# A change to a kernel

A Trainium2 kernel in raw Bass. Each change is traced through the code before it is run; then its result is given, and at the end why.

## The inputs

From the reference program:

~~~python
kernel_name = 'mk_adaln_d1_jaxref_r8_86e2e6'
~~~

The reference program's inputs, by name, type and shape:

~~~text
L0_attn_x: float32 [8, 256, 128]
L0_attn_time_decay: float32 [128]
L0_attn_time_first: float32 [128]
L0_attn_time_shift: float32 [1, 1, 128]
L0_attn_Wk: float32 [128, 128]
L0_attn_Wv: float32 [128, 128]
L0_attn_Wr: float32 [128, 128]
L0_attn_Wck: float32 [128, 512]
L0_attn_Wcv: float32 [512, 128]
L0_attn_Wcr: float32 [128, 128]
L0_attn_ln1_g: float32 [128]
L0_attn_ln1_b: float32 [128]
L0_attn_ln2_g: float32 [128]
L0_attn_ln2_b: float32 [128]
L0_ffn_w_gate: float32 [128, 8]
L0_ffn_w1: float32 [8, 128, 256]
L0_ffn_w3: float32 [8, 128, 256]
L0_ffn_w2: float32 [8, 256, 128]
L0_c: float32 [8, 128]
L0_wmod: float32 [128, 768]
~~~

## The kernel

This version passes the check below. Parts that the changes do not touch are left out, as marked.

~~~python
from contextlib import ExitStack
from itertools import chain
import concourse.bass as bass
from concourse import mybir
F32 = mybir.dt.float32
I32 = mybir.dt.int32
U32 = mybir.dt.uint32
ALU = mybir.AluOpType
ACT = mybir.ActivationFunctionType
AX_X = mybir.AxisListType.X
RMAX = bass.bass_isa.ReduceOp.max
P = 128
LN_EPS = 1e-5
# ... lines 14 to 19 stand in the diff
    def __init__(self, sem, names):
        self.sem, self.per = sem, len(names)
        self.at = {n: i + 1 for i, n in enumerate(names)}
        self.now = 0
    def value(self, group, name):
        return group * self.per + self.at[name]
    def step(self, name):
        assert self.at[name] == self.now % self.per + 1, name
        self.now += 1
        return 1
def first(g):
    return isinstance(g, int) and g == 0
def adaln_rwkv_moe(nc, x, time_decay, time_first, time_shift, Wk, Wv, Wr, Wck, Wcv, Wcr,
                   ln1_g, ln1_b, ln2_g, ln2_b, w_gate, w1, w3, w2, c, wmod, out):
    B, T, C = x.shape
    E, _, HID = w1.shape
    assert C == P and P % B == 0
    TS = P // B
    NT = T // TS
    GT = 2
    NG = NT // GT
    GS = GT * TS
    GN = GT * P
    N = B * T
    QT = 4
    NQ = NT // QT
    QN = QT * P
    FM = Wck.shape[1] // P
    HM = HID // P
    SLOTS = 2 * E
    LATE = 3
    FIRST_FULL = 4
    TURNS = NG + 3
    RP = 4
    with ExitStack() as ctx:
# ... lines 55 to 58 left out
        def sem(name):
            return ctx.enter_context(nc.semaphore(name))
        def steps(name, names):
            return Steps(sem(name), names)
# ... lines 63 to 65 left out
        K = sb("K", [P, N])
        V = sb("V", [P, N])
        SR = sb("SR", [P, N])
        Q = sb("Q", [P, N + B])
        YS = sb("YS", [P, N])
# ... lines 71 to 91 left out
        UE = sb("UE", [P, 2])
# ... lines 93 to 106 left out
        FLAG = sb("FLAG", [P, 1], I32)
        REC = sb("REC", [P, 2, GS + 1, 6, B])
        RQ, RG, RR_, RBB, RU, RINV = range(6)
# ... lines 110 to 120 left out
        YY = sb("YY", [P, GN])
        AA = sb("AA", [P, GS + 1, B])
# ... lines 123 to 143 left out
        WT = sb("WT", [P, GT, E])
        WE = sb("WE", [P, GT, E])
        SL = sb("SL", [P, 2, HM * GN])
        H3V = sb("H3V", [P, 2, GN])
        HT = sb("HT", [P, 2, HM, GN])
# ... lines 149 to 159 left out
        sT = sb("sT", [P, 9, B])
        sL = sb("sL", [P, B])
        pH1 = [pb("pH1a"), pb("pH1b")]
# ... lines 163 to 170 left out
        pool_const = steps("pool_const", ["zero", "ident", "rest"])
        mod_act = steps("mod_act", ["silu", "ct"])
        mod_pe = steps("mod_pe", ["ct", "first", "rest"])
        mod_dve = steps("mod_dve", ["sa", "ca", "rest", "cb", "sign", "abs", "size", "gate"])
        ln_dve = steps("ln_dve", [(n, i) for n in ("st", "ag") for i in range(QT)] + ["eps"]
                       + [(n, i) for n in ("scaled", "h") for i in range(QT)])
        ln2_dve = steps("ln2_dve", [(n, i) for n in ("st", "ag") for i in range(QT)] + ["eps"]
                        + [("n", i) for i in range(QT)])
        ln_pool, ln2_pool = steps("ln_pool", ["rs"]), steps("ln2_pool", ["rs"])
        ln_pe = steps("ln_pe", ["t", "k", "v", "r"])
        ln_act = steps("ln_act", ["hs", "k", "abs_k", "v", "r"])
        shift_set = sem("shift_set")
        dk_dve = steps("dk_dve", ["dk", "clip"])
        dk_pool = steps("dk_pool", ["dk", "clip"])
        kmax_dve = steps("kmax_dve", [("km", q) for q in range(NQ)] + ["wu", "um", "max", "flag"])
        u_act = steps("u_act", ["u", "iu"])
        q_act = steps("q_act", ["first"] + [("q", q) for q in range(NQ)])
        kmax_all = sem("kmax_all")
        wkv = steps("wkv", [("rb", 0), "q", ("u", 0), ("inv", 0), "carry", ("g", 0)]
# ... lines 190 to 196 stand in the diff
        a_dve = steps("a_dve", ["x1", ("st", 0), ("st", 1), ("ag", 0), ("ag", 1), "eps", ("n", 0), ("n", 1)])
        g_dve = steps("g_dve", ["t1", "xa", ("st3", 0), ("st3", 1), ("ag3", 0), ("ag3", 1), "eps3",
                                ("n3", 0), ("n3", 1), ("h3", 0), ("h3", 1),
                                "lg", ("mx", 0), ("mx", 1), ("ix", 0), ("ix", 1), "df", "ixf", "p1", "p2",
                                ("w", 0, 0), ("w", 0, 1), ("w", 1, 0), ("w", 1, 1), "wt"])
        a_pool = steps("a_pool", ["rs"])
        g_pool = steps("g_pool", ["xg", "xr", "rs3"])
        a_act = steps("a_act", ["carry", "hs2", "rr", "re0", "sq0", "re1", "sq1"])
# ... lines 205 to 214 stand in the diff
        slow_dve, slow_act, slow_copy = sem("slow_dve"), sem("slow_act"), sem("slow_copy")
        x_tok = x.rearrange("b (j s) c -> s b j c", s=TS)
        out_tok = out.rearrange("b (j s) c -> s b j c", s=TS)
        def row(v):
            return v.rearrange("(p o) -> p o", o=1)
        def difference_cols(q):
            return max(GN + B, q * QN - B), (q + 1) * QN - B
        def last_part(g):
            return min(NQ - 1, -(-((g + 1) * GN + 2 * B) // QN) - 1) if isinstance(g, int) else NQ - 1
        def cols(g, n=GN):
            return bass.ds(g * n, n)
        def ranks(g):
            return bass.ds(g * GT, GT)
        def groups(t):
            def group(g):
                return g if not isinstance(g, int) or 0 <= g < NG else None
            return group(t), group(t - 1), group(t - 2), group(t - 3)
        def expert(t, j):
            _, _, gate, late = groups(t)
            return (late, E - LATE + j) if j < LATE else (gate, j - LATE)
        def ahead(t, j):
            _, _, gate, _ = groups(t)
            return expert(t, j + 1) if j + 1 < E else (gate, E - LATE)
        def tile3(ap):
            return ap.rearrange("p (t b) -> p t b", b=B)
        block = ctx.enter_context(nc.Block())
        @block.sync
        def _(sp):
            for n in range(QT):
                sp.dma_start(X[:, n, :], x_tok[:, :, n, :]).then_inc(x_first, 16)
            for i, v in enumerate((row(time_decay), row(time_first), row(ln1_g), row(ln1_b), row(ln2_g), row(ln2_b),
# ... lines 246 to 252 left out
            with sp.Fori(0, NG) as g:
# ... lines 254 to 259 left out
        def _(pool):
# ... lines 261 to 264 left out
            for e in range(E):
                pool.memset(IOTA[:, e:e + 1], float(e))
            pool.memset(Q[:, N - B:], 1.0)
# ... lines 268 to 277 left out
            def differences(q):
                c0, c1 = difference_cols(q)
                pool.wait_ge(ln_act.sem, ln_act.value(q, "k"))
                pool.tensor_tensor(YS[:, c0:c1], K[:, c0:c1], K[:, c0 + B:c1 + B], ALU.subtract) \
                    .then_inc(dk_pool.sem, dk_pool.step("dk"))
                pool.wait_ge(dk_pool.sem, dk_pool.value(q, "dk"))
                pool.tensor_scalar(YS[:, c0:c1], YS[:, c0:c1], -2.0 * K_SAFE, 2.0 * K_SAFE, ALU.max, ALU.min) \
                    .then_inc(dk_pool.sem, dk_pool.step("clip"))
            deviations(0)
            for q in range(NQ):
                deviations2(q)
                if q + 1 < NQ:
# ... lines 290 to 294 left out
            differences(NQ - 1)
            def y_part(g):
                if not first(g):
                    pool.wait_ge(y_dve.sem, y_dve.value(g - 1, "y"))
                pool.wait_ge(ln_act.sem, ln_act.value(0 if first(g) else NQ - 1, "v"))
                pool.wait_ge(y_dve.sem, y_dve.value(g, "e2"))
                pool.tensor_tensor(F2V[:], F2[:], tile3(V[:, cols(g)]), ALU.mult).then_inc(y_pool.sem, y_pool.step("f2v"))
                pool.tensor_tensor(E2V[:], E2[:], tile3(V[:, cols(g)]), ALU.mult).then_inc(y_pool.sem, y_pool.step("e2v"))
                pool.wait_ge(y_dve.sem, y_dve.value(g, "eb"))
                pool.tensor_tensor(DEN[:], EB[:], E2[:], ALU.add).then_inc(y_pool.sem, y_pool.step("den"))
            def y_numerator(g):
                pool.wait_ge(y_dve.sem, y_dve.value(g, ("aa", B - 1)))
                pool.tensor_tensor(EAA[:], E1[:], AA[:, 0:GS, :], ALU.mult).then_inc(y_pool.sem, y_pool.step("ea"))
                pool.wait_ge(y_pool.sem, y_pool.value(g, "ea"))
                pool.tensor_tensor(NUM[:], EAA[:], E2V[:], ALU.add).then_inc(y_pool.sem, y_pool.step("num"))
            def hidden_half(g, e):
                if e >= 2:
# ... lines 312 to 320 stand in the diff
            def a_residual(g):
                pool.wait_ge(g_dve.sem, g_dve.value(g, "xa"))
                pool.tensor_tensor(XG[:], XA[:], gate_rows(0), ALU.mult).then_inc(g_pool.sem, g_pool.step("xg"))
                pool.wait_ge(g_pool.sem, g_pool.value(g, "xg"))
                pool.tensor_tensor(X[:, ranks(g), :], XG[:], X[:, ranks(g), :], ALU.add).then_inc(g_pool.sem, g_pool.step("xr"))
# ... lines 326 to 328 left out
            def accumulate(g, e):
                pool.wait_ge(w_act.sem, w_act.value(g, (e, GT - 1)))
                if e == 1:
                    if not first(g):
# ... lines 333 to 337 left out
            def finish(g):
                pool.wait_ge(e_pool.sem, e_pool.value(g, f"a{E - 1}"))
                pool.tensor_tensor(OG[:], ACC[:], gate_rows(1), ALU.mult).then_inc(e_pool.sem, e_pool.step("og"))
                pool.wait_ge(e_pool.sem, e_pool.value(g, "og"))
                if not first(g):
                    pool.wait_ge(stored, g * (16 * GT))
                pool.tensor_tensor(OUT[:], OG[:], X[:, ranks(g), :], ALU.add).then_inc(e_pool.sem, e_pool.step("out"))
# ... lines 345 to 354 stand in the diff
                    if slot == 6 and att is not None:
                        a_ln2(att)
                    if slot % 2 == 1 and g is not None and e > 0:
                        accumulate(g, e)
                    if slot == 4 and att is not None:
                        y_numerator(att)
                    if slot == 2 * LATE and late is not None:
                        finish(late)
                    if slot == 12 and att is not None:
                        a_residual(att)
                    if slot == 15 and att is not None:
# ... lines 366 to 368 left out
            with pool.Fori(FIRST_FULL, NG) as t:
                turn(t)
            for t in range(NG, TURNS):
                turn(t)
        @block.scalar
        def _(act):
# ... lines 375 to 384 left out
            act.activation(CSW[:], zero[0:B, 0:1], ACT.Silu).then_inc(warm, 1)
            act.wait_ge(c_in, 16)
            act.activation(CS[:], CB[:], ACT.Silu).then_inc(mod_act.sem, mod_act.step("silu"))
# ... lines 388 to 392 left out
            act.activation(UE[:, 0:1], u_v, ACT.Exp).then_inc(u_act.sem, u_act.step("u"))
            act.activation(UE[:, 1:2], u_v, ACT.Exp, scale=-1.0).then_inc(u_act.sem, u_act.step("iu"))
            def first_stage(q):
                act.wait_ge(ln_pe.sem, ln_pe.value(q, "t"))
                act.activation(HSh[:, bass.ds(q * QN + B, QN)], pA[:], ACT.Identity, bias=b1_v,
                                           scale=g1_v).then_inc(ln_act.sem, ln_act.step("hs"))
                act.wait_ge(ln_pe.sem, ln_pe.value(q, "k"))
                act.copy(K[:, cols(q, QN)], pH1[0][:]).then_inc(ln_act.sem, ln_act.step("k"))
                if q == 0:
                    act.wait_ge(dk_dve.sem, dk_dve.value(0, "clip"))
                    act.activation(Q[:, 0:GN + B], YS[:, 0:GN + B], ACT.Exp, bias=w_v).then_inc(q_act.sem, q_act.step("first"))
                act.activation(H3T[:, cols(q, QN)], pH1[0][:], ACT.Abs).then_inc(ln_act.sem, ln_act.step("abs_k"))
                act.wait_ge(ln_pe.sem, ln_pe.value(q, "v"))
                act.copy(V[:, cols(q, QN)], pH3[0][:]).then_inc(ln_act.sem, ln_act.step("v"))
                act.wait_ge(ln_pe.sem, ln_pe.value(q, "r"))
                act.activation(SR[:, cols(q, QN)], pH1[1][:], ACT.Tanh, scale=0.5).then_inc(ln_act.sem, ln_act.step("r"))
            def exponentials(q):
                c0, c1 = difference_cols(q)
                act.wait_ge(dk_pool.sem, dk_pool.value(q, "clip"))
                act.activation(Q[:, c0:c1], YS[:, c0:c1], ACT.Exp, bias=w_v).then_inc(q_act.sem, q_act.step(("q", q)))
            for q in range(NQ):
# ... lines 414 to 416 left out
            exponentials(NQ - 1)
            act.wait_ge(kmax_dve.sem, kmax_dve.value(0, "flag"))
            outside = act.value_load(FLAG[0:1, 0:1])
            with act.If(outside > 0):
# ... lines 421 to 425 left out
            def a_hs2(g):
                if not first(g):
                    act.wait_ge(a_pe.sem, a_pe.value(g - 1, "kk1"))
                    act.copy(HS2[:, 0:B], HS2[:, GN:GN + B]).then_inc(a_act.sem, a_act.step("carry"))
                    act.wait_ge(a_act.sem, a_act.value(g, "carry"))
                else:
                    act.activation(HS2[:, 0:B], zero[:, 0:B], ACT.Identity, bias=sh_v) \
                        .then_inc(a_act.sem, a_act.step("carry"))
                act.wait_ge(a_pe.sem, a_pe.value(g, "t_x2"))
                act.activation(HS2[:, B:B + GN], pA[:, 0:GN], ACT.Identity, bias=b2_v, scale=g2_v).then_inc(a_act.sem, a_act.step("hs2"))
            def a_mix(g, i):
                if i == 0:
                    if not first(g):
                        act.wait_ge(g_dve.sem, g_dve.value(g - 1, "t1"))
                    act.wait_ge(a_pe.sem, a_pe.value(g, "rr"))
                    act.activation(RRT[:], pA[:, 0:GN], ACT.Tanh, scale=0.5).then_inc(a_act.sem, a_act.step("rr"))
                half = slice(i * FM * GN // 2, (i + 1) * FM * GN // 2)
                act.wait_ge(a_pe.sem, a_pe.value(g, f"kk{i}"))
                act.activation(KR[:, half], (pB, pC)[i][:], ACT.Relu).then_inc(a_act.sem, a_act.step(f"re{i}"))
                act.wait_ge(a_act.sem, a_act.value(g, f"re{i}"))
                kq = KQ[:, i * FM // 2:(i + 1) * FM // 2, :].rearrange("p m n -> p (m n)")
                act.activation(kq, KR[:, half], ACT.Square).then_inc(a_act.sem, a_act.step(f"sq{i}"))
            def a_h3(g):
                act.wait_ge(g_pe.sem, g_pe.value(g, "t_h3"))
                act.copy(H3S[:], pB[:, 0:GN]).then_inc(g_act.sem, g_act.step("h3s"))
                act.copy(H3T[:, cols(g)], pB[:, 0:GN]).then_inc(g_act.sem, g_act.step("h3t"))
            def a_gate(g):
                act.wait_ge(g_dve.sem, g_dve.value(g, "df"))
# ... lines 454 to 467 stand in the diff
                elif not first(g):
                    act.wait_ge(e_pool.sem, e_pool.value(g - 1, f"a{E - 2 + e}"))
                act.wait_ge(p_pe.sem, p_pe.value(g, e))
                if e == 0:
                    act.wait_ge(we_dve.sem, we_dve.value(g, "we"))
# ... lines 473 to 475 left out
            def turn(t):
                _, att, gate, late = groups(t)
                for slot in range(SLOTS):
                    if slot == 3 and gate is not None:
                        a_h3(gate)
                    if slot == 6 and gate is not None:
                        a_gate(gate)
                    if slot == 7 and att is not None:
                        a_hs2(att)
                    g, e = expert(t, slot // 2) if slot % 2 else ahead(t, slot // 2)
                    if g is not None:
                        if slot % 2:
                            weigh(g, e)
                        else:
                            silu(g, e)
                    if slot in (8, 9) and att is not None:
# ... lines 492 to 494 left out
            with act.Fori(FIRST_FULL, NG) as t:
                turn(t)
            for t in range(NG, TURNS):
                turn(t)
        @block.vector
        def _(dve):
            def wait_apart(semaphore, value):
                dve.wait_ge(semaphore, value)
                if not isinstance(value, int):
                    dve.sem_inc(passed, 1)
            def modulation():
                dve.wait_ge(mod_pe.sem, mod_pe.value(0, "first"))
# ... lines 507 to 510 left out
            def rest_of_modulation():
# ... lines 512 to 517 left out
                dve.tensor_scalar(GSG[:], gates, 0.0, 2.0, ALU.is_ge, ALU.mult).then_inc(mod_dve.sem, mod_dve.step("sign"))
                dve.scalar_tensor_tensor(GAB[:], gates, -1.0, gates, ALU.mult, ALU.max).then_inc(mod_dve.sem, mod_dve.step("abs"))
# ... lines 520 to 522 left out
                dve.scalar_tensor_tensor(GAB[:], GSG[:], -1.0, GAB[:], ALU.add, ALU.mult).then_inc(mod_dve.sem, mod_dve.step("gate"))
# ... lines 524 to 537 left out
            def stats(q):
                yield from part_stats(q, 0, lambda n: X[:, q * QT + n, :], ln_dve)
            def modulated(q):
                dve.wait_ge(ln_dve.sem, ln_dve.value(q, "eps"))
                for n in range(QT):
                    dve.scalar_tensor_tensor(XN[:, n, :], X[:, q * QT + n, :], MV[:, 0, n, 0:1], MOD[:, 1, :],
                                             ALU.subtract, ALU.mult).then_inc(ln_dve.sem, ln_dve.step(("scaled", n)))
                    yield
                dve.wait_ge(ln_pool.sem, ln_pool.value(q, "rs"))
                for n in range(QT):
                    dve.wait_ge(ln_dve.sem, ln_dve.value(q, ("scaled", n)))
                    dve.scalar_tensor_tensor(H[:, q * QT + n, :], XN[:, n, :], RS[:, 0, n:n + 1], MOD[:, 0, :],
                                             ALU.mult, ALU.add).then_inc(ln_dve.sem, ln_dve.step(("h", n)))
                    yield
                yield from part_stats(q, 1, lambda n: H[:, q * QT + n, :], ln2_dve)
            def normed(q):
                dve.wait_ge(ln2_pool.sem, ln2_pool.value(q, "rs"))
                if not first(q):
                    dve.wait_ge(ln_pe.sem, ln_pe.value(q - 1, "t"))
                for n in range(QT):
                    dve.tensor_scalar(HN[:, n, :], H[:, q * QT + n, :], MV[:, 1, n, 0:1], RS[:, 1, n:n + 1],
                                      ALU.subtract, ALU.mult).then_inc(ln2_dve.sem, ln2_dve.step(("n", n)))
                    yield
            def first_difference():
                dve.wait_ge(ln_act.sem, ln_act.value(0, "k"))
                dve.tensor_tensor(YS[:, 0:GN + B], K[:, 0:GN + B], K[:, B:GN + 2 * B], ALU.subtract) \
                    .then_inc(dk_dve.sem, dk_dve.step("dk"))
                dve.wait_ge(dk_dve.sem, dk_dve.value(0, "dk"))
                dve.tensor_scalar(YS[:, 0:GN + B], YS[:, 0:GN + B], -2.0 * K_SAFE, 2.0 * K_SAFE, ALU.max, ALU.min) \
                    .then_inc(dk_dve.sem, dk_dve.step("clip"))
            def largest_k(q):
                dve.wait_ge(ln_act.sem, ln_act.value(q, "abs_k"))
# ... lines 570 to 572 left out
            def range_check():
                dve.scalar_tensor_tensor(VA[:], VEC[:, 0:2], -1.0, VEC[:, 0:2], ALU.mult, ALU.max) \
# ... lines 575 to 577 left out
                dve.tensor_scalar(KM[:, NQ:NQ + 2], VA[:], K_SAFE / W_SAFE, None, ALU.mult) \
                    .then_inc(kmax_dve.sem, kmax_dve.step("um"))
                yield
                dve.wait_ge(kmax_dve.sem, kmax_dve.value(0, "um"))
                dve.tensor_reduce(KMM[:], KM[:], AX_X, ALU.max).then_inc(kmax_dve.sem, kmax_dve.step("max"))
                yield
            def choose_path():
# ... lines 585 to 592 stand in the diff
                yield from stats(1)
                for q in range(1, NQ):
                    yield from modulated(q)
                    if q + 1 < NQ:
                        yield from stats(q + 1)
                    yield from largest_k(q - 1)
                    yield from normed(q)
            dve.memset(REC[:, 0, 0, :, :], 0.0).then_inc(wkv_start.sem, wkv_start.step("z"))
            dve.memset(AA[:, 0, :], 0.0).then_inc(wkv_start.sem, wkv_start.step("aa"))
            dve.wait_ge(wkv_start.sem, wkv_start.value(0, "z"))
            dve.memset(REC[:, 0, 0, RG, :], 1.0).then_inc(wkv_start.sem, wkv_start.step("g"))
            dve.memset(REC[:, 0, 0, RBB, :], 1.0).then_inc(wkv_start.sem, wkv_start.step("bb"))
            dve.memset(REC[:, 0, 0, RINV, :], 1e30).then_inc(wkv_start.sem, wkv_start.step("inv"))
            def wkv_steps(g, half, s0, s1, side):
                for s in range(s0, s1):
                    if s > 0 or first(g):
                        was, now = REC[:, half, s], REC[:, half, s + 1]
                    else:
                        was, now = REC[:, 1 - half, GS], REC[:, half, 1]
                    if s > 0:
                        dve.wait_ge(wkv.sem, wkv.value(g, ("g", s - 1)))
                    elif first(g):
                        dve.wait_ge(wkv_start.sem, wkv_start.value(0, "q"))
                    else:
                        dve.wait_ge(wkv.sem, wkv.value(g - 1, ("g", GS - 1)))
                    u2 = was[:, RU:RU + 1, :].broadcast_to((P, 2, B))
                    dve.scalar_tensor_tensor(now[:, RR_:RBB + 1, :], u2, 1.0, was[:, RQ:RG + 1, :],
                                             ALU.add, ALU.mult).then_inc(wkv.sem, wkv.step(("rb", s)))
                    if s == 0:
                        dve.wait_ge(q_act.sem, q_act.value(0, "first" if first(g) else ("q", last_part(g))))
                        dve.tensor_copy(REC[:, half, 1:, RQ, :], tile3(Q[:, bass.ds(g * GN + B, GN)])) \
# ... lines 624 to 627 left out
                    dve.scalar_tensor_tensor(now[:, RU, :], now[:, RR_, :], R_CAP, now[:, RBB, :],
                                             ALU.min, ALU.mult).then_inc(wkv.sem, wkv.step(("u", s)))
                    dve.reciprocal(now[:, RINV, :], now[:, RR_, :]).then_inc(wkv.sem, wkv.step(("inv", s)))
                    if s == 0:
                        last = REC[:, 0 if first(g) else 1 - half, 0 if first(g) else GS, RG:]
                        dve.tensor_copy(REC[:, half, 0, RG:], last).then_inc(wkv.sem, wkv.step("carry"))
# ... lines 634 to 636 left out
                    dve.tensor_scalar(now[:, RG, :], now[:, RINV, :], 1.0 / R_CAP, 1.0,
                                      ALU.max, ALU.min).then_inc(wkv.sem, wkv.step(("g", s)))
                    next(side, None)
            def y_records(g, half):
                before, r_inv = REC[:, half, 0:GS, RR_, :], REC[:, half, 0:GS, RINV, :]
                if first(g):
                    dve.wait_ge(u_act.sem, u_act.value(0, "iu"))
                else:
                    dve.wait_ge(y_pool.sem, y_pool.value(g - 1, "num"))
                dve.wait_ge(wkv.sem, wkv.value(g, ("g", GS - 1)))
                dve.tensor_scalar(F1[:], before, 1.0, None, ALU.min).then_inc(y_dve.sem, y_dve.step("f1"))
                yield
                dve.tensor_scalar(F2[:], r_inv, 1.0, None, ALU.min).then_inc(y_dve.sem, y_dve.step("f2"))
                yield
                dve.tensor_scalar(E1[:], before, UE[:, 1:2], 1.0, ALU.mult, ALU.min).then_inc(y_dve.sem, y_dve.step("e1"))
                yield
                dve.tensor_scalar(E2[:], r_inv, UE[:, 0:1], 1.0, ALU.mult, ALU.min).then_inc(y_dve.sem, y_dve.step("e2"))
                yield
                dve.wait_ge(y_dve.sem, y_dve.value(g, "e1"))
                dve.tensor_tensor(EB[:], E1[:], REC[:, half, 0:GS, RBB, :], ALU.mult).then_inc(y_dve.sem, y_dve.step("eb"))
                yield
            def y_scan(g):
                if first(g):
                    dve.wait_ge(wkv_start.sem, wkv_start.value(0, "aa"))
                else:
                    dve.wait_ge(y_dve.sem, y_dve.value(g - 1, "carry"))
                dve.wait_ge(y_pool.sem, y_pool.value(g, "f2v"))
                for b in range(B):
                    dve.tensor_tensor_scan(AA[:, 1:, b], F1[:, :, b], F2V[:, :, b], AA[:, 0, b:b + 1],
                                           ALU.mult, ALU.add).then_inc(y_dve.sem, y_dve.step(("aa", b)))
                    yield
            def y_reciprocal(g):
                dve.wait_ge(y_pool.sem, y_pool.value(g, "den"))
                piece = GS // RP
                for i in range(RP):
                    dve.reciprocal(RDEN[:, i * piece:(i + 1) * piece, :], DEN[:, i * piece:(i + 1) * piece, :]) \
# ... lines 673 to 691 stand in the diff
                    dve.wait_ge(a_pe.sem, a_pe.value(g - 1, "t_att"))
                dve.scalar_tensor_tensor(ATT[:], SR[:, cols(g)], 1.0, YY[:], ALU.add, ALU.mult) \
                    .then_inc(y_dve.sem, y_dve.step("att"))
                yield
            def norm(g, src, k, dve_steps, stat, aggr, eps):
# ... lines 697 to 708 left out
            def a_x1(g):
                if not first(g):
                    dve.wait_ge(g_dve.sem, g_dve.value(g - 1, "xa"))
                dve.wait_ge(a_pe.sem, a_pe.value(g, "t_att"))
                pa = pA[:, 0:GN].rearrange("p (n c) -> p n c", c=C)
                dve.scalar_tensor_tensor(X1[:], pa, 0.5, H[:, ranks(g), :], ALU.mult, ALU.add).then_inc(a_dve.sem, a_dve.step("x1"))
                yield
                wait_apart(a_dve.sem, a_dve.value(g, "x1"))
                yield from norm(g, lambda n: X1[:, n, :], 0, a_dve, "st", "ag", "eps")
            def a_x2(g):
                dve.wait_ge(a_pool.sem, a_pool.value(g, "rs"))
                for n in range(GT):
                    dve.tensor_scalar(X2N[:, n, :], X1[:, n, :], MV[:, 0, n, 0:1], RS[:, 0, n:n + 1],
                                                 ALU.subtract, ALU.mult).then_inc(a_dve.sem, a_dve.step(("n", n)))
                    yield
            def a_mixed(g):
                dve.wait_ge(a_pe.sem, a_pe.value(g, "kv"))
                dve.wait_ge(a_act.sem, a_act.value(g, "rr"))
                kv = pA[:, 0:GN].rearrange("p (n c) -> p n c", c=C)
                dve.scalar_tensor_tensor(T1[:], RRT[:].rearrange("p (n c) -> p n c", c=C), 1.0, kv,
                                                    ALU.add, ALU.mult).then_inc(g_dve.sem, g_dve.step("t1"))
                yield
                dve.wait_ge(g_dve.sem, g_dve.value(g, "t1"))
                if not first(g):
                    dve.wait_ge(g_pool.sem, g_pool.value(g - 1, "xg"))
                dve.scalar_tensor_tensor(XA[:], T1[:], 0.5, X1[:], ALU.mult, ALU.add).then_inc(g_dve.sem, g_dve.step("xa"))
# ... lines 735 to 738 left out
            def a_n3(g):
                dve.wait_ge(g_dve.sem, g_dve.value(g, "eps3"))
                for n in range(GT):
                    dve.scalar_tensor_tensor(N3[:, n, :], xr(g)(n), MV[:, 1, n, 0:1], MOD[:, 4, :],
                                             ALU.subtract, ALU.mult).then_inc(g_dve.sem, g_dve.step(("n3", n)))
                    yield
            def a_h3(g):
                dve.wait_ge(g_pool.sem, g_pool.value(g, "rs3"))
                dve.wait_ge(g_dve.sem, g_dve.value(g, ("n3", GT - 1)))
                if not first(g):
                    dve.wait_ge(g_pe.sem, g_pe.value(g - 1, "t_h3"))
                for n in range(GT):
                    dve.scalar_tensor_tensor(H3[:, n, :], N3[:, n, :], RS[:, 1, n:n + 1], MOD[:, 3, :],
                                             ALU.mult, ALU.add).then_inc(g_dve.sem, g_dve.step(("h3", n)))
                    yield
            def a_top2(g):
                dve.wait_ge(g_pe.sem, g_pe.value(g, "logits"))
                dve.tensor_copy(LG[:], pC[:, 0:GT * E].rearrange("p (n e) -> p n e", e=E)).then_inc(g_dve.sem, g_dve.step("lg"))
# ... lines 757 to 770 left out
            def a_weights(g):
                dve.wait_ge(g_act.sem, g_act.value(g, "th"))
                dve.tensor_scalar(PR[:, :, 0], TH[:], 0.5, 0.5, ALU.mult, ALU.add).then_inc(g_dve.sem, g_dve.step("p1"))
                yield
                dve.tensor_scalar(PR[:, :, 1], TH[:], -0.5, 0.5, ALU.mult, ALU.add).then_inc(g_dve.sem, g_dve.step("p2"))
                yield
                dve.wait_ge(g_dve.sem, g_dve.value(g, "p2"))
                for n in range(GT):
                    for k in range(2):
                        dve.tensor_scalar(WA[:, k, n, :], IOTA[:], IXF[:, n, k:k + 1], PR[:, n, k:k + 1],
                                                     ALU.is_equal, ALU.mult).then_inc(g_dve.sem, g_dve.step(("w", n, k)))
                        yield
                dve.wait_ge(g_dve.sem, g_dve.value(g, ("w", 1, 1)))
                dve.tensor_tensor(WT[:], WA[:, 0], WA[:, 1], ALU.add).then_inc(g_dve.sem, g_dve.step("wt"))
                yield
            def weights_in(g):
                if not first(g):
                    dve.wait_ge(w_act.sem, w_act.value(g - 1, (E - 1, GT - 1)))
# ... lines 789 to 826 stand in the diff
                    if slot == 1:
                        yield from a_h3(gate)
                    if slot == 5:
                        yield from a_top2(gate)
                    if slot == 7:
                        yield from a_weights(gate)
                        yield from weights_in(gate)
            def turn(t, half):
                rec, _, _, _ = groups(t)
# ... lines 836 to 842 stand in the diff
                    else:
                        for _ in side:
                            pass
                for _ in side:
                    pass
            def general_path():
# ... lines 849 to 852 left out
                dve.memset(sBB[:], 1.0).then_inc(slow_copy, 1)
                dve.wait_ge(slow_copy, 1)
                dve.sem_clear(slow_copy)
                with dve.Fori(0, T) as t:
                    kt, vt = K[:, cols(t, B)], V[:, cols(t, B)]
                    def link(ins):
                        count[0] += 1
                        ins.then_inc(slow_dve, 1)
                        if count[0] == per:
                            wait_apart(slow_dve, t * per + count[0])
                        else:
                            dve.wait_ge(slow_dve, t * per + count[0])
                    link(dve.tensor_tensor(sM[:], sPP[:], kt, ALU.max))
                    link(dve.scalar_tensor_tensor(sP[:], kt, u_v, sPP[:], ALU.add, ALU.max))
                    link(dve.tensor_tensor(sD[:, 0], sPP[:], sP[:], ALU.subtract))
                    link(dve.scalar_tensor_tensor(sD[:, 1], kt, u_v, sP[:], ALU.add, ALU.subtract))
                    link(dve.tensor_tensor(sD[:, 2], sPP[:], sM[:], ALU.subtract))
                    link(dve.tensor_tensor(sD[:, 3], kt, sM[:], ALU.subtract))
                    link(dve.tensor_scalar(sT[:, 8], sM[:], w_v, None, ALU.add))
                    dve.wait_ge(slow_act, t * 2 + 1)
                    link(dve.tensor_tensor(sT[:, 0:2], sE[:, 0:4:2], sAA[:].rearrange("p (o b) -> p o b", o=1)
                                           .broadcast_to((P, 2, B)), ALU.mult))
                    link(dve.tensor_tensor(sT[:, 2:4], sE[:, 1:4:2], vt.rearrange("p (o b) -> p o b", o=1)
                                           .broadcast_to((P, 2, B)), ALU.mult))
                    link(dve.tensor_tensor(sT[:, 4:6], sE[:, 0:4:2], sBB[:].rearrange("p (o b) -> p o b", o=1)
                                           .broadcast_to((P, 2, B)), ALU.mult))
                    link(dve.tensor_tensor(sT[:, 0], sT[:, 0], sT[:, 2], ALU.add))
# ... lines 880 to 890 stand in the diff
                pass
            modulation()
            for _ in chain(modulated(0), normed(0)):
                pass
            rest_of_modulation()
            first_difference()
            dve.wait_ge(q_act.sem, q_act.value(0, "first"))
            dve.wait_ge(wkv_start.sem, wkv_start.value(0, "inv"))
            dve.tensor_copy(REC[:, 0, 0, RQ, :], Q[:, 0:B]).then_inc(wkv_start.sem, wkv_start.step("q"))
            side = rest_of_first_stage()
# ... lines 901 to 907 stand in the diff
                turn(pair * 2, 0)
                turn(pair * 2 + 1, 1)
            for t in range(NG, TURNS):
                turn(t, t % 2)
        @block.tensor
        def _(pe):
            pe.wait_ge(pool_const.sem, pool_const.value(0, "ident"))
            pe.wait_ge(mod_act.sem, mod_act.value(0, "silu"))
# ... lines 916 to 918 left out
            pe.matmul(pH3[1][:, 0:2 * C], CT[:], WMOD[:, 0:2 * C], start=True, stop=True) \
                .then_inc(mod_pe.sem, mod_pe.step("first"))
# ... lines 921 to 924 left out
            def first_stage(q):
                if not first(q):
                    pe.wait_ge(ln_act.sem, ln_act.value(q - 1, "r"))
# ... lines 928 to 931 left out
                pe.wait_ge(ln_act.sem, ln_act.value(q, "hs"))
                for w, p, name in ((WK, pH1[0], "k"), (WV, pH3[0], "v"), (WR, pH1[1], "r")):
                    pe.matmul(p[:], w[:], HSh[:, cols(q, QN)], start=True, stop=True).then_inc(ln_pe.sem, ln_pe.step(name))
            first_stage(0)
            with pe.Fori(1, NQ) as q:
# ... lines 937 to 941 left out
            pe.wait_ge(ln_act.sem, ln_act.value(NQ - 1, "r"))
# ... lines 943 to 946 left out
            def a_att(g):
                if not first(g):
                    pe.wait_ge(g_dve.sem, g_dve.value(g - 1, "t1"))
                pe.wait_ge(y_dve.sem, y_dve.value(g, "att"))
# ... lines 951 to 954 left out
            def a_mix(g):
# ... lines 956 to 959 left out
                if not first(g):
                    pe.wait_ge(g_dve.sem, g_dve.value(g - 1, "lg"))
                a_half(0)
            def a_half(i):
                for m in range(FM // 2):
                    f = i * FM // 2 + m
                    ins = pe.matmul((pB, pC)[i][:, m * GN:(m + 1) * GN], WCK[:, f * P:(f + 1) * P], HS2[:, 0:GN],
# ... lines 967 to 977 left out
            def a_h3(g):
                pe.wait_ge(g_dve.sem, g_dve.value(g, ("h3", GT - 1)))
                to_tokens(lambda n: H3[:, n, :], pB).then_inc(g_pe.sem, g_pe.step("t_h3"))
            def a_logits(g):
                pe.wait_ge(g_act.sem, g_act.value(g, "h3s"))
                for n in range(GT):
                    ins = pe.matmul(pC[:, n * E:(n + 1) * E], H3S[:, n * P:(n + 1) * P], WG[:], start=True, stop=True)
                ins.then_inc(g_pe.sem, g_pe.step("logits"))
            def hidden(g, e):
# ... lines 987 to 1005 stand in the diff
                    pe.wait_ge(w_act.sem, w_act.value(g - 1, (E - 1, GT - 1)))
                for n in range(GT):
                    for m in range(HM):
                        ins = pe.matmul(pY[:, n * C:(n + 1) * C], HT[:, e % 2, m, n * P:(n + 1) * P], W2[:, e, m, :],
                                        start=(m == 0), stop=(m == HM - 1))
                ins.then_inc(p_pe.sem, p_pe.step(e))
            def turn(t):
                _, att, gate, _ = groups(t)
                for slot in range(SLOTS):
                    if slot == 4 and gate is not None:
                        a_logits(gate)
                    if slot == 7 and att is not None:
                        a_x2(att)
                    g, e = expert(t, slot // 2) if slot % 2 else ahead(t, slot // 2)
                    if g is not None:
# ... lines 1021 to 1024 left out
                    if slot == 2 and gate is not None:
                        a_h3(gate)
                    if slot == 4 and att is not None:
                        a_att(att)
                    if slot == 8 and att is not None:
                        a_mix(att)
                    if slot == 9 and att is not None:
                        a_half(1)
                    if slot == 10 and att is not None:
# ... lines 1034 to 1036 left out
            with pe.Fori(FIRST_FULL, NG) as t:
                turn(t)
            for t in range(NG, TURNS):
# ... lines 1040 to 1044 left out
def kernel(**inputs):
    import numpy as _np
    import concourse.bacc as _bacc
    from concourse import mybir as _mybir
    from concourse.bass_utils import run_bass_kernel_spmd as _run
    nc = _bacc.Bacc("TRN2", target_bir_lowering=False, num_devices=1)
    arrays, args = {}, []
    for name in _INS:
        a = _np.ascontiguousarray(inputs[name])
        arrays[f"in_{name}_dram"] = a
        args.append(nc.dram_tensor(f"in_{name}_dram", a.shape, _mybir.dt.from_np(a.dtype), kind="ExternalInput").ap())
    for i, (shape, dtype) in enumerate(_OUTS):
        dt = _mybir.dt.from_np(_np.dtype(dtype))
        args.append(nc.dram_tensor(f"out_{i}_dram", shape, dt, kind="ExternalOutput").ap())
# ... lines 1059 to 1062 left out
~~~

## The check

Each version is built for the chip and then run in the instruction-level simulator with its race detector on. The run must end, and the outputs must be finite and agree with the reference within bounds. A version can fail by a data race, a semaphore race, a deadlock, NaN or inf, wrong values, a read of memory that it has not written, or a refusal by the build. The simulator fills memory that was never written with NaN and refuses most reads of bytes that still belong to an earlier tile. The race detector takes semaphore waits and drains, with what follows from them, as order. Queue order serves between TensorE's matmuls and transposes, except in the row-tile case below; on another engine it does not order a compute instruction's write after an earlier compute instruction's read, whatever the distance. It also counts as data races, when nothing orders them, two engines on one PSUM bank and 32-partition quadrant, reads included; two matmuls from different row tiles of one tiling mode into one bank and quadrant; and two Pool instructions in which different Q7 cores both read or both write the same 16 partitions, the cores being counted from each operand's start partition. A wait on an engine's compute instruction covers its earlier compute instructions. Most reads of SBUF or PSUM bytes last written under another tensor's name are refused, padding included.

## Change 1, to the kernel above

~~~diff
--- before.py
+++ after.py
@@ -14,6 +14,7 @@
 MIN_GATE = 0.25
 PP_START = -1e38
 R_CAP = 2.0 ** 60
+NOTHING = 1e-30
 K_SAFE = 12.0
 W_SAFE = 16.0
 class Steps:
@@ -190,7 +191,7 @@
                     + [(n, s) for s in range(1, GS) for n in ("rb", "u", "inv", "g")])
         wkv_start = steps("wkv_start", ["z", "aa", "g", "bb", "inv", "q"])
         y_dve = steps("y_dve", ["f1", "f2", "e1", "e2", "eb"] + [("aa", b) for b in range(B)]
-                      + [("rden", i) for i in range(RP)] + ["carry", "y", "att"])
+                      + [("rden", i) for i in range(RP)] + ["y", "carry", "att"])
         y_pool = steps("y_pool", ["f2v", "e2v", "den", "ea", "num"])
         a_pe = steps("a_pe", ["t_att", "t_x2", "rr", "kk0", "kk1", "kv"])
         g_pe = steps("g_pe", ["t_h3", "logits"])
@@ -205,10 +206,10 @@
         g_act = steps("g_act", ["h3s", "h3t", "th"])
         h_pe = steps("h_pe", list(range(E)))
         p_pe = steps("p_pe", list(range(E)))
-        s_act = steps("s_act", [(n, e) for e in range(E) for n in ("h3", "silu")])
+        s_act = steps("s_act", [(n, e) for e in range(E) for n in ("silu", "h3")])
         w_act = steps("w_act", [(e, n) for e in range(E) for n in range(GT)])
-        m_dve = steps("m_dve", list(range(E)))
-        m_pool = steps("m_pool", list(range(E)))
+        m_first = steps("m_first", list(range(E)))
+        m_second = steps("m_second", list(range(E)))
         we_dve = steps("we_dve", ["we"])
         e_pool = steps("e_pool", [f"a{e}" for e in range(1, E)] + ["og", "out"])
         passed = sem("passed")
@@ -312,9 +313,9 @@
                     pool.wait_ge(p_pe.sem, p_pe.value(g, e - 2))
                 elif not first(g):
                     pool.wait_ge(p_pe.sem, p_pe.value(g - 1, E - 2 + e))
-                pool.wait_ge(s_act.sem, s_act.value(g, ("silu", e)))
+                pool.wait_ge(s_act.sem, s_act.value(g, ("h3", e)))
                 pool.tensor_tensor(HT[:, e % 2, 1, :], SL[:, e % 2, GN:], H3V[:, e % 2, :], ALU.mult) \
-                    .then_inc(m_pool.sem, m_pool.step(e))
+                    .then_inc(m_second.sem, m_second.step(e))
             def a_ln2(g):
                 pool.wait_ge(a_dve.sem, a_dve.value(g, "eps"))
                 pool.tensor_tensor(RS[:, 0, 0:GT], VE[:, 0, 0:GT], NHALF[:, 0:GT], ALU.pow).then_inc(a_pool.sem, a_pool.step("rs"))
@@ -345,10 +346,10 @@
             def gate_rows(k):
                 return GAB[:, k:k + 1, :].broadcast_to((P, GT, C))
             def turn(t):
-                _, att, gate, late = groups(t)
+                rec, att, gate, late = groups(t)
                 for slot in range(SLOTS):
                     g, e = expert(t, slot // 2)
-                    if slot % 2 == 0 and g is not None:
+                    if slot % 2 == 0 and g is not None and rec is not None:
                         hidden_half(g, e)
                     if slot == 0 and att is not None:
                         y_part(att)
@@ -454,14 +455,14 @@
                 act.activation(TH[:], DF[:], ACT.Tanh, scale=0.5).then_inc(g_act.sem, g_act.step("th"))
             def silu(g, e):
                 if e >= 2:
-                    act.wait_ge(m_dve.sem, m_dve.value(g, e - 2))
-                    act.wait_ge(m_pool.sem, m_pool.value(g, e - 2))
+                    act.wait_ge(m_first.sem, m_first.value(g, e - 2))
+                    act.wait_ge(m_second.sem, m_second.value(g, e - 2))
                 elif not first(g):
-                    act.wait_ge(m_dve.sem, m_dve.value(g - 1, E - 2 + e))
-                    act.wait_ge(m_pool.sem, m_pool.value(g - 1, E - 2 + e))
+                    act.wait_ge(m_first.sem, m_first.value(g - 1, E - 2 + e))
+                    act.wait_ge(m_second.sem, m_second.value(g - 1, E - 2 + e))
                 act.wait_ge(h_pe.sem, h_pe.value(g, e))
+                act.activation(SL[:, e % 2], pH1[e % 2][:], ACT.Silu).then_inc(s_act.sem, s_act.step(("silu", e)))
                 act.copy(H3V[:, e % 2, :], pH3[e % 2][:, GN:]).then_inc(s_act.sem, s_act.step(("h3", e)))
-                act.activation(SL[:, e % 2], pH1[e % 2][:], ACT.Silu).then_inc(s_act.sem, s_act.step(("silu", e)))
             def weigh(g, e):
                 if e >= 2:
                     act.wait_ge(e_pool.sem, e_pool.value(g, f"a{max(e - 2, 1)}"))
@@ -585,8 +586,10 @@
                 dve.wait_ge(kmax_all, 1)
                 dve.tensor_scalar(FLAG[:], KMA[:], K_SAFE, None, ALU.is_gt).then_inc(kmax_dve.sem, kmax_dve.step("flag"))
                 dve.wait_ge(kmax_dve.sem, kmax_dve.value(0, "flag"))
-                outside.append(dve.value_load(FLAG[0:1, 0:1]))
-                with dve.If(outside[0] > 0):
+                outside = dve.value_load(FLAG[0:1, 0:1])
+                dve.wait_ge(ln_act.sem, ln_act.value(NQ - 1, "v"))
+                dve.wait_ge(q_act.sem, q_act.value(0, ("q", NQ - 1)))
+                with dve.If(outside > 0):
                     general_path()
             def rest_of_first_stage():
                 dve.wait_ge(x_rest, 16 * (NT - QT))
@@ -673,19 +676,15 @@
                         .then_inc(y_dve.sem, y_dve.step(("rden", i)))
                     yield
             def y_att(g):
-                dve.wait_ge(y_pool.sem, y_pool.value(g, "ea"))
-                dve.tensor_copy(AA[:, 0, :], AA[:, GS, :]).then_inc(y_dve.sem, y_dve.step("carry"))
-                yield
                 if not first(g):
                     dve.wait_ge(y_dve.sem, y_dve.value(g - 1, "att"))
                 dve.wait_ge(y_dve.sem, y_dve.value(g, ("rden", RP - 1)))
                 dve.wait_ge(y_pool.sem, y_pool.value(g, "num"))
                 dve.tensor_tensor(tile3(YY[:]), NUM[:], RDEN[:], ALU.mult).then_inc(y_dve.sem, y_dve.step("y"))
                 yield
-                wait_apart(y_dve.sem, y_dve.value(g, "y"))
-                with dve.If(outside[0] > 0):
-                    dve.tensor_copy(YY[:], YS[:, cols(g)]).then_inc(slow_copy, 1)
-                    wait_apart(slow_copy, g + 1)
+                dve.tensor_copy(AA[:, 0, :], AA[:, GS, :]).then_inc(y_dve.sem, y_dve.step("carry"))
+                yield
+                dve.wait_ge(y_dve.sem, y_dve.value(g, "y"))
                 if first(g):
                     dve.wait_ge(ln_act.sem, ln_act.value(0, "r"))
                 else:
@@ -789,38 +788,43 @@
                 dve.wait_ge(g_dve.sem, g_dve.value(g, "wt"))
                 dve.tensor_copy(WE[:], WT[:]).then_inc(we_dve.sem, we_dve.step("we"))
                 yield
-            def hidden_half(g, e):
+            def hidden_half(g, e, both):
                 if e >= 2:
                     dve.wait_ge(p_pe.sem, p_pe.value(g, e - 2))
                 elif not first(g):
                     dve.wait_ge(p_pe.sem, p_pe.value(g - 1, E - 2 + e))
                 dve.wait_ge(s_act.sem, s_act.value(g, ("silu", e)))
                 dve.tensor_tensor(HT[:, e % 2, 0, :], SL[:, e % 2, 0:GN], pH3[e % 2][:, 0:GN], ALU.mult) \
-                    .then_inc(m_dve.sem, m_dve.step(e))
-                yield
+                    .then_inc(m_first.sem, m_first.step(e))
+                yield
+                if both:
+                    dve.wait_ge(s_act.sem, s_act.value(g, ("h3", e)))
+                    dve.tensor_tensor(HT[:, e % 2, 1, :], SL[:, e % 2, GN:], H3V[:, e % 2, :], ALU.mult) \
+                        .then_inc(m_second.sem, m_second.step(e))
+                    yield
             def side_work(t, half, slot):
                 _, att, gate, _ = groups(t)
                 if att is not None:
-                    if slot == 0:
-                        yield from y_records(att, 1 - half)
                     if first(att) and slot == 1:
                         yield from largest_k(NQ - 1)
                         yield from range_check()
-                    if slot == 2:
+                    if first(att) and slot == 3:
+                        choose_path()
+                    if slot == (3 if first(att) else 0):
+                        yield from y_records(att, 1 - half)
+                    if slot == (4 if first(att) else 2):
                         yield from y_scan(att)
-                    if slot == 3:
+                    if slot == (5 if first(att) else 3):
                         yield from y_reciprocal(att)
-                    if slot == 4:
-                        if first(att):
-                            choose_path()
+                    if slot == (7 if first(att) else 4):
                         yield from y_att(att)
-                    if slot == 5:
+                    if slot == (9 if first(att) else 5):
                         yield from a_x1(att)
-                    if slot == 7:
+                    if slot == (11 if first(att) else 7):
                         yield from a_x2(att)
-                    if slot == 12:
+                    if slot == (15 if first(att) else 12):
                         yield from a_mixed(att)
-                    if slot == 14:
+                    if slot == (15 if first(att) else 14):
                         yield from a_stats3(att)
                         yield from a_n3(att)
                 if gate is not None:
@@ -836,7 +840,7 @@
                 side = iter(())
                 for slot in range(SLOTS):
                     g, e = expert(t, slot // 2)
-                    urgent = hidden_half(g, e) if slot % 2 == 0 and g is not None else ()
+                    urgent = hidden_half(g, e, rec is None) if slot % 2 == 0 and g is not None else ()
                     side = chain(urgent, side, side_work(t, half, slot))
                     if rec is not None:
                         wkv_steps(rec, half, slot * GS // SLOTS, (slot + 1) * GS // SLOTS, side)
@@ -880,11 +884,19 @@
                     link(dve.tensor_tensor(sAA[:], sT[:, 1], sT[:, 3], ALU.add))
                     link(dve.tensor_tensor(sT[:, 6], sT[:, 4], sE[:, 1], ALU.add))
                     link(dve.reciprocal(sT[:, 7], sT[:, 6]))
-                    link(dve.tensor_tensor(YS[:, cols(t, B)], sT[:, 0], sT[:, 7], ALU.mult))
+                    link(dve.tensor_tensor(vt, sT[:, 0], sT[:, 7], ALU.mult))
                     link(dve.tensor_tensor(sBB[:], sT[:, 5], sE[:, 3], ALU.add))
                     dve.wait_ge(slow_act, t * 2 + 2)
                     link(dve.tensor_tensor(sPP[:], sT[:, 8], sL[:], ALU.add))
                     assert count[0] == per
+                dve.memset(REC[:], NOTHING).then_inc(slow_copy, 1)
+                dve.memset(Q[:], NOTHING).then_inc(slow_copy, 1)
+                dve.memset(UE[:], 1.0).then_inc(slow_copy, 1)
+                dve.wait_ge(slow_copy, 3)
+                for field, value in ((RG, 1.0), (RBB, 1.0), (RINV, 1.0 / NOTHING)):
+                    for half in range(2):
+                        dve.memset(REC[:, half, :, field, :], value).then_inc(slow_copy, 1)
+                dve.wait_ge(slow_copy, 9)
             dve.wait_ge(pool_const.sem, pool_const.value(0, "rest"))
             dve.wait_ge(x_first, 16 * QT)
             for _ in stats(0):
@@ -901,7 +913,6 @@
             wkv_steps(0, 0, 0, GS, side)
             for _ in side:
                 pass
-            outside = []
             for t in range(1, FIRST_FULL):
                 turn(t, t % 2)
             with dve.Fori(FIRST_FULL // 2, NG // 2) as pair:
@@ -987,19 +998,19 @@
                 if e == 0:
                     pe.wait_ge(g_act.sem, g_act.value(g, "h3t"))
                 if e >= 2:
-                    pe.wait_ge(m_dve.sem, m_dve.value(g, e - 2))
-                    pe.wait_ge(m_pool.sem, m_pool.value(g, e - 2))
+                    pe.wait_ge(m_first.sem, m_first.value(g, e - 2))
+                    pe.wait_ge(m_second.sem, m_second.value(g, e - 2))
                 elif not first(g):
-                    pe.wait_ge(m_dve.sem, m_dve.value(g - 1, E - 2 + e))
-                    pe.wait_ge(m_pool.sem, m_pool.value(g - 1, E - 2 + e))
+                    pe.wait_ge(m_first.sem, m_first.value(g - 1, E - 2 + e))
+                    pe.wait_ge(m_second.sem, m_second.value(g - 1, E - 2 + e))
                 for w, p in ((W1, pH1[e % 2]), (W3, pH3[e % 2])):
                     for m in range(HM):
                         ins = pe.matmul(p[:, m * GN:(m + 1) * GN], w[:, e, m * P:(m + 1) * P], H3T[:, cols(g)],
                                         start=True, stop=True)
                 ins.then_inc(h_pe.sem, h_pe.step(e))
             def project(g, e):
-                pe.wait_ge(m_dve.sem, m_dve.value(g, e))
-                pe.wait_ge(m_pool.sem, m_pool.value(g, e))
+                pe.wait_ge(m_first.sem, m_first.value(g, e))
+                pe.wait_ge(m_second.sem, m_second.value(g, e))
                 if e >= 1:
                     pe.wait_ge(w_act.sem, w_act.value(g, (e - 1, GT - 1)))
                 elif not first(g):
~~~

### Trace

1. Hunks in order.
- Constant NOTHING = 1e-30.
- y_dve order becomes "y", "carry", "att".
- s_act order becomes "silu", "h3"; m_dve/m_pool are renamed m_first/m_second.
- Pool hidden_half waits for "h3" and increments m_second; Pool runs it only while rec is not None.
- Scalar silu(): the Silu into SL now precedes the copy of pH3[:, GN:] into H3V.
- choose_path waits for the last V and Q, then branches.
- y_att: the carry moves after y, and the per-group If is removed.
- Vector hidden_half takes `both` and in the last turns also writes HT[..., 1, :].
- side_work slots move for group 0.
- general_path writes y into V, then fills REC, Q and UE.
- PE waits follow the new names.

2. Carry order. "ea" on Pool reads AA[:, 0:GS]; the carry writes AA[:, 0]. The old wait on "ea" is gone. Is the write still after that read? `dve.wait_ge(y_pool.sem, y_pool.value(g, "num"))` stands before y, "num" comes after "ea", and Pool waits on "ea" before it. "ea" itself waited for `("aa", B - 1)`, so AA[:, GS] has landed too. The next scan waits for carry of g-1. Pool's y_part waits for "y" of g-1 and touches F2V, E2V and DEN, not AA. That closes.

3. YY. ATT reads YY after `dve.wait_ge(y_dve.sem, y_dve.value(g, "y"))`, and the next y waits for "att". With the If gone, slow_copy has no remaining wait in y_att. In general_path slow_copy is cleared after its first use, then gets 3 increments and a wait for 3, then 6 more (3 fields × 2 halves) and a wait for 9. The counts agree. The field memsets overlap memset(REC), which is covered by the wait for 3.

4. choose_path at slot 3 of turn 1. DVE now reaches it before y_records(0). Pool's y_part(0) at slot 0 waits for "e2" of group 0, so a producer of kmax_all placed after y_part on Pool would close a cycle. The producer line is left out. Within the turn, Pool's printed lines from y_part to y_numerator hold no such increment; in the old code one placed after a_ln2 would already have blocked. Nothing printed shows a cycle. The scalar queue issues all of first_stage and exponentials(NQ-1) before its wait for "flag", so the new waits on "v" and ("q", NQ-1) can be met.

5. Group 0's later slots. In turn 1 gate is None, so no expert work competes. att work drains at the turn's end through `for _ in side`. Pool, scalar and PE wait on these in the same relative order: x1, rs, x2, t1, xa, xr. y_scan(0) at slot 4 comes after y_records at slot 3. The y_dve step assertions follow f1..eb, aa, rden, y, carry, att. No inversion appears.

6. silu and its readers. Sizes: GT=2, so GN=256; QN=512. pH3[0][:] is copied into V's QN columns, so pH3 is 512 fp32 = 2048 bytes per partition, one bank. Pool multiplies the second half of SL only, so HM=2. The scalar order for expert e is now:
 `act.activation(SL[:, e % 2], pH1[e % 2][:], ACT.Silu)` increments ("silu", e), then
 `act.copy(H3V[:, e % 2, :], pH3[e % 2][:, GN:])` increments ("h3", e).
 Which wait guards each reader of pH3? Pool reads H3V after ("h3", e), which is sound. Vector does `dve.wait_ge(s_act.sem, s_act.value(g, ("silu", e)))` and then reads `pH3[e % 2][:, 0:GN]`.

7. Real values for g=0, e=0: with E experts, s_act "silu" of e=0 is value 1 and "h3" is 2. Before the change they were 2 and 1, so waiting for silu also covered the copy. Now DVE passes at 1 while the scalar copy of columns 256..511 is only about to start. DVE reads columns 0..255 of the same 2 KiB bank in all four quadrants. Does anything else order them? DVE's other wait in hidden_half, for e=0 with first(g), is none; for e>=2 it is p_pe of e-2, which says nothing of this copy. The scalar engine does not wait on DVE between Silu and copy. Nothing orders the pair in either direction. The Trainium skill's PSUM page states that ScalarE-read with VectorE-read on one bank and quadrant collides even at disjoint columns, and the check counts it as a race, reads included.

8. First time reached: expert(2, 3) = (gate 0, e 0), slot 6 of turn 2. It recurs for each expert of each group, and it does not depend on a rare schedule. In turns with rec None, DVE waits for "h3" only after this first multiply, so that wait comes too late.

9. m_second in the tail. In turn NG-1, Pool's last increment is for (gate, 4) at slot 14 (taking E=8, since 2E slots reach 15). In turn NG, DVE's first is for expert 5 of the same group. DVE waits for p_pe(3), silu(5) and h3(5); PE's hidden(5) and scalar's silu(5) need only m_second(3). Nothing printed makes Pool's increment for 4 precede DVE's for 5, so a wait for value(g, 4) could be met by either. This is a second fault, a semaphore race, but only in turn NG, much later.

10. PE reuse of pH3. hidden(e) waits for m_second(e-2), which follows the "h3" copy, and for m_first(e-2), which follows the DVE read. Sound outside the tail.

11. Weighing. The unordered DVE and scalar reads of bank pH3[e % 2] are met at turn 2; the shared m_second increments come only at turn NG. Carry, choose_path and the memsets close. The forecast is a data race on a PSUM bank, reported first.

Verdict before the run: it fails with a data race (chance of passing: 4 in 100).

### Result

The version failed with a data race.

~~~text
PsumBankConflict: PSUM bank conflict (core 0): DVE READ(pH3a) and the earlier Activation READ(pH3a) both use PSUM bank 2, partitions 0-31, and nothing orders them: the earlier instruction is Activation instruction #52 and engine DVE is only synchronized with Activation instructions through #51.
Prior Instruction I-677 : ACT TensorCopy out=[dt.float32@H3V_set:[[512, 128], [1, 256]]] in=[dt.float32@pH3a_set+256:[[512, 128], [1, 256]]]  update:S[s_act]++1
Current Instruction I-2238 : DVE TensorTensor wait:S[s_act]>=1 out=[dt.float32@HT_set:[[1024, 128], [1, 256]]] in=[dt.float32@SL_set:[[1024, 128], [1, 256]], dt.float32@pH3a_set:[[512, 128], [1, 256]]] op=AluOpType.mult  update:S[m_first]++1
~~~

## Trying a fix

Steps 6 to 8: I-677 is the scalar copy of `pH3a`, I-2238 the Vector multiply passing at `s_act` 1, before "h3" makes 2. Vector must wait for "h3", which keeps Silu first. Step 9's `m_second` handover also needs Vector to wait for the preceding count.

~~~diff
--- before.py
+++ after.py
@@ -794,10 +794,10 @@
                 elif not first(g):
                     dve.wait_ge(p_pe.sem, p_pe.value(g - 1, E - 2 + e))
-                dve.wait_ge(s_act.sem, s_act.value(g, ("silu", e)))
+                dve.wait_ge(s_act.sem, s_act.value(g, ("h3", e)))
                 dve.tensor_tensor(HT[:, e % 2, 0, :], SL[:, e % 2, 0:GN], pH3[e % 2][:, 0:GN], ALU.mult) \
                     .then_inc(m_first.sem, m_first.step(e))
                 yield
                 if both:
-                    dve.wait_ge(s_act.sem, s_act.value(g, ("h3", e)))
+                    dve.wait_ge(m_second.sem, m_second.value(g, e) - 1)
                     dve.tensor_tensor(HT[:, e % 2, 1, :], SL[:, e % 2, GN:], H3V[:, e % 2, :], ALU.mult) \
                         .then_inc(m_second.sem, m_second.step(e))
~~~

Waiting for "h3" puts the copy before every Vector read of the bank, and covers Silu too. In the tail, `value(g, e) - 1` holds the first Vector increment behind Pool's last one; Pool's multiply needs nothing from turn NG, so no cycle closes. Later waits are met by Vector's own increments. The remaining risk is a fault in the moved group 0 work or in left-out lines. Chance of passing: 88 in 100.

The patched version passed the check.

The pass confirms that waiting for "h3" closes the bank race while Silu stays first; the patched version was not run on a chip. The patch cures the fault. It gives up Vector's first multiply beside the scalar copy, the overlap that was the fault. The `m_second` wait orders Pool's last increment before Vector's first, and the later ones repeat Vector's own order. No run tested either changed wait alone, so no run proves the need for the `m_second` wait.

## Why change 1 failed

The deciding rule, two engines on one PSUM bank and quadrant with reads included, comes from the check. Before the change the copy came ahead of the Silu, and a wait on an engine's compute instruction covers its earlier compute instructions.

A chip is exposed too: the Trainium skill's PSUM page reports that ScalarE and VectorE reads of one bank and quadrant collide even at disjoint columns, with an error and mostly wrong data when they overlap. This kernel on a chip is not run.

The trace in hindsight. The forecast before the run was right, and steps 6 and 7 decided it. Step 8's turn 2, slot 6 recounts correctly from `expert(2, 3)`.

Step 4 rested on the left-out producer of `kmax_all`, and step 9 took E=8 as an inference.

Step 9's second fault, Pool and DVE both incrementing `m_second` around the start of the tail, was never reported by a run: the first version stopped earlier, and the patched version already holds the extra wait. The pass of the patched version settles the doubt of step 4 and the carry check, in the simulator. It settles the memset check of step 3 only if the inputs took the branch into `general_path`, which is not shown.

To carry over. When two instructions on one engine swap order and their semaphore steps are renumbered, recheck every reader that waited only for the formerly later one, above all another engine reading the same PSUM bank and quadrant, even at other columns.
